# A change to a kernel

A Trainium2 kernel in raw Bass. Each change is traced through the code before it is run; then its result is given, and at the end why.

## The inputs

The reference program's inputs, by name, type and shape:

~~~text
x: float32 [2, 512, 1024]
ctx_4096: float32 [2, 1024, 1024]
L0_attn_Wqkv: float32 [1024, 768]
L0_attn_bqkv: float32 [768]
L0_attn_Wo: float32 [256, 1024]
L0_attn_bo: float32 [1024]
L0_xattn_x1_scale: float32 [1]
L0_xattn_x1_zp: float32 [1]
L0_xattn_x2_scale: float32 [1]
L0_xattn_x2_zp: float32 [1]
L0_ffn_c1_w: float32 [16, 1024]
L0_ffn_c2_w: float32 [3584, 16]
L0_ffn_w1: float32 [3584, 1024]
L0_ffn_w2t: float32 [3584, 1024]
~~~

## The kernel

This version passes the check below. Parts that the changes do not touch are left out, as marked.

~~~python
from contextlib import ExitStack
import concourse.bass as bass
from concourse import mybir
P = 128
F32 = mybir.dt.float32
F32R = mybir.dt.float32r
BF16 = mybir.dt.bfloat16
ALU = mybir.AluOpType
ACT = mybir.ActivationFunctionType
AX = mybir.AxisListType
KB = 1024
BANK = 512
# ... lines 13 to 15 left out
WARM = 44
PICK_STEP = 2.0 ** 120
ROUND = 12582912.0
QMAX = 255.0
CENTRE = 128.0
def job_order():
    both = lambda kind, a: [(kind, a, 0), (kind, a, 1)]
    jobs = both("T1", 0) + both("T1", 1) + both("T1", 2) + [("V", 0, 0)] + both("T1", 3)
    jobs += [("V", 0, 1), ("Q", 0, 0), ("R", 0), ("Q", 0, 1), ("R", 1), ("Q", 0, 2), ("Q", 0, 3), ("V", 1, 0)]
    jobs += [("S", 0, i) for i in range(4)]
    jobs += [("Q", 1, c) for c in range(4)] + [("V", 1, 1)]
    jobs += [("PT", 0, i) for i in range(4)] + [("S", 1, i) for i in range(4)] + both("O", 0)
    jobs += [("PT", 1, i) for i in range(4)]
    jobs += both("WO", 0) + both("WO", 1) + both("O", 1)
    for t in range(2, 6):
        jobs += both("WO", t)
    jobs += both("CB", 0) + both("WO", 6) + both("XA", 0) + both("CB", 1) + both("WO", 7) + both("XA", 1)
    for t in range(2, 7):
        jobs += both("XA", t)
    jobs += both("T3", 0) + both("T3", 1) + both("XA", 7)
    for t in range(2, 6):
        jobs += both("T3", t)
    jobs += [("U", 0)] + both("T3", 6) + both("T3", 7)
    return jobs
JOBS = job_order()
NJ = len(JOBS)
PLAIN = 1
FIRST_ORDER = [(0, 0), (1, 0), (0, 1), (1, 1)]
FAST_ORDER = [(0, 0), (1, 1), (0, 1), (1, 0)]
C_BANK = {(0, 0): 4, (0, 1): 2, (1, 1): 1, (1, 0): 0}
FIRST_C_BANK = {(0, 0): 5, (1, 0): 0, (0, 1): 1, (1, 1): 2}
FIRST_BANKS = [3, 4, 5, 1, 2, 0, 3, 4, 5, 1, 2, 0, 3, 4, 5, 1]
UNIT_BANKS = [5, 3, 4, 1, 2, 0, 5, 3, 4, 1, 2, 0, 5, 3, 4, 1]
SUMS = ("u2", "u4", "c11", "u7", "v22", "c22", "c12", "c21")
PRODS, MASKED = 3, 3
SUMMED = [(t, h) for t in range(4, 8) for h in range(2)]
T_CUTS = [(1, 0), (2, 0), (1, 1), (2, 1), (3, 0), (3, 1), (4, 0), (4, 1)]
CHAINS = [(0, 0, 1), (0, 1, 1), (0, 2, 2), (0, 4, 4), (1, 0, 2), (1, 2, 2), (1, 4, 2), (1, 6, 2), (2, 0, 2), (2, 2, 2), (2, 4, 2), (2, 6, 2)]
W_ORDER = (2, 0, 1)
VAR_ORDER = [(1, t) for t in range(7)] + [(2, 0), (1, 7)] + [(2, t) for t in range(1, 8)]
HI_KINDS = ("T1", "Q", "V", "PT", "O", "T3")
def nth(*job):
    return JOBS.index(job)
def last_in(b):
    return max(n for n in range(NJ) if n % RING == b)
def nth_hi(*job):
    return sum(j[0] in HI_KINDS for j in JOBS[:nth(*job)])
def nth_chain(rnd, t):
    return next(n for n, (r, first, count) in enumerate(CHAINS) if r == rnd and first <= t < first + count)
def decoder_layer(nc, x_in, xT_in, ctx_in, wqkv, bqk, bv, wo, bo, s1, z1, s2, z2, c1, c2, w1, w2, out):
    D = x_in.shape[2]
    NT = x_in.shape[0]
    NB = 2
    TB = NT // NB
    KD = D // P
    HD = wqkv.shape[3]
    DC = HD // P
    RANK = c1.shape[2]
    SLOTS = P // RANK
    BLK = 64
    NG = c2.shape[0]
    GH = c2.shape[2]
    GJ = GH // P
    SB = TB * P
    PAIRS = NT // 2
    SCALE = 1.0 / 16.0
    assert (D, NT, HD, GH, SB, HD ** 0.5) == (1024, 8, 256, BANK // 2, BANK, 1 / SCALE)
    base = (nc.sbuf_base + 31) // 32 * 32
    def at(name, kb, shape, dt):
        t = nc.alloc_sbuf_tensor_at(name, shape, dt, offset=base + int(kb * KB))
# ... lines 86 to 121 left out
    H = KD // 2
# ... lines 123 to 134 left out
    T_raw = {n: at(f"T{n}_raw", kb, [P, H, SB], F32) for n, kb in ((1, 104), (2, 128), (3, 120), (4, 128))}
    B11_raw = at("B11_raw", 120, [P, H, SB], F32)
# ... lines 137 to 180 left out
    with ExitStack() as ctx:
        banks = ctx.enter_context(nc.psum_tensor("bank", [P, 8 * BANK], F32))
        bank = [banks[:, i * BANK:(i + 1) * BANK] for i in range(8)]
# ... lines 184 to 210 left out
        bank_free = sem("bank_free")
# ... lines 212 to 250 left out
        A_hi_done = sem("A_hi_done")
        A_lo_done = sem("A_lo_done")
# ... lines 253 to 257 left out
        T_summing = sem("T_summing")
# ... lines 259 to 285 left out
        def nth_var(rnd, t):
            return VAR_ORDER.index((rnd, t))
# ... lines 288 to 291 left out
        def cuts_before(g):
            if isinstance(g, int) and g < PLAIN:
                return 4 * g
            return (g - PLAIN) * 7 + 4 * PLAIN
        def fast(g, per, n):
            return (g - PLAIN) * per + (n + 1)
        def summed(g, name):
            return fast(g, len(SUMS), SUMS.index(name))
        def c_order(g):
            return FIRST_ORDER if isinstance(g, int) and g == 0 else FAST_ORDER
        def tile_order(g):
            first = isinstance(g, int) and g == 0
            return list(range(NT)) if first else list(range(TB, NT)) + list(range(TB))
        def c_bank(g, r, b):
            first = isinstance(g, int) and g == 0
            return (FIRST_C_BANK if first else C_BANK)[r, b]
        def unit_banks(g):
            return FIRST_BANKS if isinstance(g, int) and g == 0 else UNIT_BANKS
# ... lines 310 to 313 left out
        B11, B12, B21, B22 = xT_block(0, 0), xT_block(0, 1), xT_block(1, 0), xT_block(1, 1)
# ... lines 315 to 322 left out
        def tokens(half):
            return slice(2 * P * half, 2 * P * (half + 1))
        block = ctx.enter_context(nc.Block())
        @block.sync
        def _(sp):
# ... lines 328 to 381 left out
            def turn_mask(g, n):
                sp.wait_ge(pick_ready, g * PAIRS + (n + 1))
                sp.sem_inc(turning, 1)
                half = slice(2 * (n % 2), 2 * (n % 2) + 2)
                sp.dma_start_transpose(mask_T[n // 2][:, half, :, :].rearrange("p t r m -> p (t r) m"),
# ... lines 387 to 416 left out
        def _(pool):
# ... lines 418 to 421 left out
            for n, i in enumerate(W_ORDER):
                for h in range(2):
# ... lines 424 to 428 left out
                    nc.gpsimd.tensor_tensor(W_lo[:, i, k, :], W_raw[:, i, k, :], W_hi[:, i, k, :].bitcast(F32),
                                            ALU.subtract).then_inc(W_lo_done, 1)
            pool.wait_ge(bias_loaded, 48)
            def add_bo(*tiles):
                for t in tiles:
# ... lines 434 to 437 left out
                    nc.gpsimd.tensor_tensor(x[:, t, :], x[:, t, :], bo_b[:, :], ALU.add).then_inc(bo_added, 1)
            def lo_xT(p):
                for h in range(2):
                    pool.wait_ge(xT_hi_done, 2 * p + h + 1)
                    at_pair = token_pair(p, h)
                    nc.gpsimd.tensor_tensor(xT_lo[1][at_pair], xT_raw[at_pair], xT_hi[1][at_pair].bitcast(F32),
                                            ALU.subtract).then_inc(xT_lo_done, 1)
# ... lines 445 to 449 left out
            def add_q2(b, i):
# ... lines 451 to 458 left out
                add = q2_sum[b][:, :].bitcast(F32) if i > 1 else q2[b][:, 0, :]
                nc.gpsimd.tensor_tensor(q2_sum[b][:, :], add, q2[b][:, i, :],
                                        ALU.add).then_inc(q2_summed if i == KD - 1 else summing, 1)
            def cut_Wo():
                pool.wait_ge(Wo_hi_done, 1)
                nc.gpsimd.tensor_tensor(Wo_lo[:, :, :], Wo_raw[:, :, :], Wo_hi[:, :, :].bitcast(F32),
                                        ALU.subtract).then_inc(Wo_lo_done, 1)
            def convert_ctx(*tiles):
                for i in tiles:
# ... lines 468 to 470 left out
                    nc.gpsimd.tensor_scalar(q2[i // KD][:, i % KD, :], ctx_slot[i % 4], -(ROUND + CENTRE), 1.0,
                                            ALU.add, ALU.mult).then_inc(q2_done, 1)
            convert_ctx(0, 1)
            add_bo(6)
            convert_ctx(2, 3)
            add_bo(7)
            convert_ctx(4, 5, 6, 7)
            add_q2(0, 1)
            convert_ctx(8, 9, 10, 11)
            add_q2(0, 2)
            add_q2(0, 3)
            convert_ctx(12, 13, 14)
            add_q2(0, 4)
            convert_ctx(15)
            cut_Wo()
            add_q2(0, 5)
            add_q2(0, 6)
            add_q2(0, 7)
            pool.wait_ge(c1_hi_done, 1)
            odd = c1_cut[:, :, :, :].rearrange("p k (a s) r -> p k a s r", s=2)[:, :, :, 1, :]
            nc.gpsimd.tensor_tensor(odd, c1_wide.to_broadcast([P, KD, SLOTS // 2, RANK]), odd.bitcast(F32),
                                    ALU.subtract).then_inc(c1_done, 1)
            for i in range(1, KD):
                add_q2(1, i)
            def add_corr(t):
                pool.wait_ge(normed, TB + t + 1)
                pool.wait_ge(bank_free, nth("CB", t // TB, 1) + 1)
                nc.gpsimd.tensor_tensor(x[:, t, :], x[:, t, :], corr[:, t // TB, :], ALU.add).then_inc(corr_added, 1)
            def norm3(t):
                pool.wait_ge(rstd_ready, nth_chain(2, t) + 1)
                if t >= 4:
                    pool.wait_ge(mm_done, nth("T3", t - 4, 1) + 1)
                nc.gpsimd.tensor_scalar(xn3[t % 4][:, :], x[:, t, :], rstd[:, t:t + 1], nmr[:, t:t + 1], ALU.mult,
                                        ALU.add).then_inc(normed3, 1)
            def lo_A(g, i, raw, hi, lo):
                pool.wait_ge(A_hi_done, cuts_before(g) + (i + 1))
                nc.gpsimd.tensor_tensor(lo[:, :, :], raw[:, :, :], hi[:, :, :].bitcast(F32), ALU.subtract).then_inc(A_lo_done, 1)
            def lo_w2(g, j):
                pool.wait_ge(w2_hi_done, g * GJ + (j + 1))
                nc.gpsimd.tensor_tensor(w2_lo[:, j, :], w2_raw[:, j, :], w2_hi[:, j, :].bitcast(F32), ALU.subtract).then_inc(w2_lo_done, 1)
            def plain_lo(g, i):
                lo_A(g, i, raws[i], (slot0, slot1, slot2, cut_tmp)[i], (lo_A11, lo_r12, lo_r21, lo_r22)[i])
            steps = [0]
            def T_step(dst, a, b, op, part):
                a, b = (v[:, :, part].bitcast(F32) for v in (a, b))
# ... lines 516 to 524 stand in the diff
                T_step(T_raw[4], B21[0], T_raw[2], ALU.subtract, tokens(half))
                T_step(T_raw[4], T_raw[4], B21[1], ALU.add, tokens(half))
            def lo_T(n, half):
                pool.wait_ge(T_hi_done, T_CUTS.index((n, half)) + 1)
                m = tokens(half)
                nc.gpsimd.tensor_tensor(T_lo[n][:, :, m], T_raw[n][:, :, m], T_hi[n][:, :, m].bitcast(F32),
                                        ALU.subtract).then_inc(T_lo_done, 1)
            plain_lo(0, 0)
            for t in range(NT):
                add_corr(t)
            nc.gpsimd.iota(order[:, :], pattern=[[-1, BLK]], base=BLK, channel_multiplier=0,
                           allow_small_or_imprecise_dtypes=True).then_inc(order_counted, 1)
            pool.wait_ge(order_counted, 1)
            nc.gpsimd.tensor_scalar(order[:, :], order[:, :], PICK_STEP, 0.0, ALU.mult, ALU.add).then_inc(order_ready, 1)
            def lo_c2(g):
                if g == 0:
                    pool.wait_ge(A_lo_done, 2)
                else:
                    pool.wait_ge(T_summing, steps[0])
                pool.wait_ge(c2_hi_done, g + 1)
                half = slice(P // 2, P)
                nc.gpsimd.tensor_tensor(c2_stack[half, :], c2_raw[half, :], c2_stack[half, :].bitcast(F32),
                                        ALU.subtract).then_inc(c2_done, 1)
                pool.wait_ge(c2_done, g + 1)
            for t in range(6):
                norm3(t)
            plain_lo(0, 1)
            lo_c2(0)
            for t in range(6, NT):
                norm3(t)
            plain_lo(0, 2)
# ... lines 556 to 562 stand in the diff
            lo_w2(0, 1)
            pool.wait_ge(bank_free, NJ)
            lo_T(1, 1)
            lo_T(2, 1)
            sum_T3(0)
            sum_T3(1)
            lo_c2(1)
            sum_T4(0)
            sum_T4(1)
            lo_T(3, 0)
            lo_T(3, 1)
            lo_T(4, 0)
            lo_T(4, 1)
            def combine(g, n, dst, a, b, op):
                nc.gpsimd.tensor_tensor(dst[:, :, :], a[:, :, :], b[:, :, :], op).then_inc(comb_done, 1)
                pool.wait_ge(comb_done, fast(g, 4, n))
            def add_mask(g, dst, part, r, b):
                for n in range(2):
                    pool.wait_ge(mask_loaded[2 * b + n], (g - PLAIN) * 16 + 16)
                nc.gpsimd.tensor_tensor(by_tile(dst), by_tile(part), mask_of(r, b), ALU.add).then_inc(masked, 1)
            with pool.Fori(PLAIN, NG) as g:
                pool.wait_ge(r_loaded[2], g * 16 + 16)
                pool.wait_ge(r_loaded[3], g * 16 + 16)
                combine(g, 0, tmp, r21, r22, ALU.add)
                lo_A(g, 0, r11, slot0, lo_A11)
                lo_A(g, 1, tmp, slot1, lo_S1)
                combine(g, 1, tmp, tmp, r11, ALU.subtract)
                combine(g, 2, r21, r11, r21, ALU.subtract)
                pool.wait_ge(r_loaded[1], g * 16 + 16)
                combine(g, 3, r11, r12, tmp, ALU.subtract)
                lo_A(g, 2, tmp, slot2, cut_tmp)
                lo_A(g, 3, r12, slot0, lo_r12)
# ... lines 595 to 606 left out
        def _(act):
# ... lines 608 to 610 left out
                if on_act(rnd, t):
                    act.wait_ge(var_done, nth_var(rnd, s.stop - 1) + 1)
                else:
                    act.wait_ge(mv_done, s.stop)
                nc.scalar.activation(sdev[:, s], var[rnd][:, s] if on_act(rnd, t) else mv[:, s, 1], ACT.Sqrt, bias=eps,
                                     scale=4.0).then_inc(sdev_ready, 1)
            def variance(rnd, t):
                n = nth_var(rnd, t)
                act.wait_ge(mean_ready, n + 1)
                if n >= 2:
                    act.wait_ge(var_done, n - 1)
                nc.scalar.activation(spread[:, n % 2, :], x[:, t, :], ACT.Square, bias=mean32[rnd][:, t:t + 1],
                                     scale=1.0 / 32.0, accum_out=var[rnd][:, t:t + 1]).then_inc(var_done, 1)
            def norm(rnd, t):
                act.wait_ge(rstd_ready, nth_chain(rnd, t) + 1)
                if rnd == 0 and t >= 2:
                    act.wait_ge(mm_done, nth("T1", t - 2, 1) + 1)
                if rnd == 1 and t < 2:
                    act.wait_ge(q2_done, 2 * KD - 1 + t)
                if rnd == 1 and t >= 2:
                    act.wait_ge(q1_done, t - 1)
                dst = xn[:, t % 2, :]
                mul, add = (qmul, qadd) if rnd == 1 else (rstd, nmr)
                func = ACT.Relu if rnd == 1 else ACT.Identity
                nc.scalar.activation(dst, x[:, t, :], func, bias=add[:, t:t + 1],
                                     scale=mul[:, t:t + 1]).then_inc(normed, 1)
            def hi_T(rnd, t, h):
                job = ("T1" if rnd == 0 else "T3", t, h)
                act.wait_ge(mm_done, nth(*job) + 1)
                nc.scalar.activation(
                    xT_hi[t // TB][:, 4 * h:4 * h + 4, (t % TB) * P:(t % TB + 1) * P],
                    job_bank(*job)[:, :].rearrange("p (k m) -> p k m", k=4), ACT.Copy).then_inc(hi_done, 1)
            def hi_first(t):
                hi_T(2, t, 0)
                hi_T(2, t, 1)
                nc.scalar.activation(B11_raw[:, :, t * P:(t + 1) * P],
                                     job_bank("T3", t, 0)[:, :].rearrange("p (k m) -> p k m", k=4),
                                     ACT.Copy).then_inc(B11_copied, 1)
            def hi_xT(p):
                for h in range(2):
                    if h == 0:
                        act.wait_ge(xT_normed, p + 1)
                    else:
                        act.wait_ge(bank_free, nth("R", p) + 1)
                    at_pair = token_pair(p, h)
                    nc.scalar.activation(xT_hi[1][at_pair], xT_raw[at_pair], ACT.Copy).then_inc(xT_hi_done, 1)
            def hi_W(i, h):
                act.wait_ge(W_loaded[i][h], 16)
                k = slice(h * KD // 2, (h + 1) * KD // 2)
                nc.scalar.activation(W_hi[:, i, k, :], W_raw[:, i, k, :], ACT.Copy).then_inc(W_hi_done, 1)
            def hi_Q(b, c):
                act.wait_ge(mm_done, nth("Q", b, c) + 1)
                if b == 0 and c == 0:
                    act.wait_ge(bias_loaded, 48)
                dst = (q_hi if c < DC else k_hi)[b]
                nc.scalar.activation(dst[:, c % DC, :], job_bank("Q", b, c)[:, :], ACT.Identity,
                                     bias=bqk_s[:, c:c + 1], scale=1.0).then_inc(hi_done, 1)
            def hi_V(b, i):
                act.wait_ge(vbias_added, 2 * b + i + 1)
                if (b, i) == (1, 0):
                    act.wait_ge(W_lo_done, 6)
                if (b, i) == (0, 0):
                    for s, pv in enumerate(value_halves(0, 0)):
                        last = nc.scalar.activation(v_hi[0][:, s, :], pv, ACT.Copy)
                    last.then_inc(hi_done, 1)
                    return
                nc.scalar.activation(v_hi[b][:, 2 * i:2 * i + 2, :],
                                     job_bank("V", b, i)[:, :].rearrange("p (t d) -> p t d", t=2),
                                     ACT.Copy).then_inc(hi_done, 1)
            def exp(b, i):
                n = b * TB + i
                act.wait_ge(nbias_ready, n + 1)
# ... lines 683 to 692 left out
                                     ACT.Copy).then_inc(hi_done, 1)
            def hi_O(b, c):
                act.wait_ge(mm_done, nth("O", b, c) + 1)
                nc.scalar.activation(oT_hi[b][:, c, :], job_bank("O", b, c)[:, :], ACT.Copy).then_inc(hi_done, 1)
            def scale_ctx(i):
                act.wait_ge(ctx_loaded[i % 4], 16 * (i // 4 + 1))
                nc.scalar.activation(ctx_slot[i % 4], ctx_slot[i % 4], ACT.Relu, bias=qp[:, 3:4],
                                     scale=inv2).then_inc(ctx_scaled, 1)
            def centre_q1(t):
                act.wait_ge(q1_rounded, t + 1)
                if t == 0:
                    act.wait_ge(uncentre_ready, 1)
                if t == 3:
                    act.wait_ge(c1_done, 1)
                if t >= 4:
                    act.wait_ge(q1T_loaded[t % 4], 16 * (t // 4))
                nc.scalar.activation(q1[:, t % 4, :], xn[:, t % 2, :], ACT.Identity, bias=uncentre, scale=1.0,
                                     accum_out=q1_sum[:, t:t + 1]).then_inc(q1_done, 1)
            def hi_A(g, i, src, slot):
                nc.scalar.activation(slot[:, :, :], src[:, :, :], ACT.Copy).then_inc(A_hi_done, 1)
            def plain_hi(g, i):
                if i == 0:
                    act.wait_ge(mm_done, nth("O", 1, 1) + 1)
                act.wait_ge(r_loaded[i], 16 * g + 16)
                hi_A(g, i, raws[i], (slot0, slot1, slot2, cut_tmp)[i])
            def hi_w2(g, j):
                act.wait_ge(w2_loaded[j], g * 16 + 16)
                if isinstance(g, int) and g == 0:
                    act.wait_ge(mm_done, nth("XA", NT - 1, 1) + 1)
                nc.scalar.activation(w2_hi[:, j, :], w2_raw[:, j, :], ACT.Copy).then_inc(w2_hi_done, 1)
            def hi_T_sum(n, half):
# ... lines 724 to 738 stand in the diff
            def copy_p1(g):
                act.wait_ge(prod_done, fast(g, PRODS, 0))
                nc.scalar.activation(p1, bank[0][:, :], ACT.Copy).then_inc(p1_copied, 1)
            def hi_u(b):
                if b == 0:
                    act.wait_ge(mm_done, nth("U", 0) + 1)
                else:
                    act.wait_ge(u1_done, 1)
                nc.scalar.activation(u_stack[:, b * SB:(b + 1) * SB], u_bank[b][:, :], ACT.Copy).then_inc(u_hi_done, 1)
            def hi_c2(g):
                act.wait_ge(c2_loaded, (g + 1) * 16 * SLOTS)
                nc.scalar.activation(c2_stack[:, :], c2_raw[:, :], ACT.Copy).then_inc(c2_hi_done, 1)
            def row_biases():
                nc.scalar.activation(rowbias[:, :], q1_sum[:, :], ACT.Identity, bias=rb_add,
                                     scale=rb_mul).then_inc(rowbias_ready, 1)
            def hi_h(g, r, b):
                if isinstance(g, int) and g < PLAIN:
                    act.wait_ge(hid_done, 4 * g + c_order(g).index((r, b)) + 1)
                else:
                    act.wait_ge(sum_done, summed(g, f"c{r + 1}{b + 1}"))
                    if (r, b) == (1, 1):
                        act.wait_ge(masked, fast(g, MASKED, 1))
                nc.scalar.activation(h_hi[:, r, b * SB:(b + 1) * SB], bank[c_bank(g, r, b)][:, :],
                                     ACT.Relu).then_inc(h_hi_done, 1)
            def both(f, *a):
                f(*a, 0)
                f(*a, 1)
            act.wait_ge(eps_ready, 1)
            nc.scalar.activation(eps_root, eps, ACT.Sqrt).then_inc(root_table, 1)
            roots(0, 0)
            roots(0, 1)
            norm(0, 0)
            norm(0, 1)
            both(hi_T, 0, 0)
            hi_W(W_ORDER[0], 1)
            both(hi_T, 0, 1)
# ... lines 775 to 778 left out
            both(hi_T, 0, 2)
            hi_W(W_ORDER[1], 1)
            hi_V(0, 0)
            both(hi_T, 0, 3)
# ... lines 783 to 825 left out
            nc.scalar.activation(c1_cut[:, :, :, :], c1_wide.to_broadcast([P, KD, SLOTS, RANK]),
                                 ACT.Copy).then_inc(c1_hi_done, 1)
            variance(1, 0)
            variance(1, 1)
            hi_O(1, 0)
            roots(1, 0)
            hi_O(1, 1)
            norm(1, 0)
            norm(1, 1)
            centre_q1(0)
            variance(1, 2)
            centre_q1(1)
            variance(1, 3)
            roots(1, 2)
            plain_hi(0, 0)
            variance(1, 4)
            norm(1, 2)
            norm(1, 3)
            variance(1, 5)
            roots(1, 4)
            centre_q1(2)
            centre_q1(3)
            variance(1, 6)
            norm(1, 4)
            norm(1, 5)
            variance(2, 0)
            variance(1, 7)
            roots(1, 6)
            centre_q1(4)
            norm(1, 6)
            centre_q1(5)
            variance(2, 1)
            roots(2, 0)
            norm(1, 7)
            centre_q1(6)
            centre_q1(7)
            variance(2, 2)
            variance(2, 3)
            roots(2, 2)
            variance(2, 4)
            variance(2, 5)
            roots(2, 4)
            hi_first(0)
            hi_first(1)
            variance(2, 6)
            plain_hi(0, 1)
            hi_c2(0)
            hi_first(2)
            hi_first(3)
            both(hi_T, 2, 4)
            both(hi_T, 2, 5)
            variance(2, 7)
            roots(2, 6)
            hi_u(0)
# ... lines 880 to 891 stand in the diff
            hi_h(0, *FIRST_ORDER[0])
            hi_h(0, *FIRST_ORDER[1])
            act.wait_ge(score_done, PAIRS)
            hi_c2(1)
            hi_h(0, *FIRST_ORDER[2])
            hi_h(0, *FIRST_ORDER[3])
            both(hi_T_sum, 3)
            both(hi_T_sum, 4)
            with act.Fori(PLAIN, NG) as g:
                act.wait_ge(hid_done, g * 4)
                act.wait_ge(r_loaded[0], g * 16 + 16)
                hi_A(g, 0, r11, slot0)
                act.wait_ge(comb_done, fast(g, 4, 0))
                hi_A(g, 1, tmp, slot1)
                act.wait_ge(comb_done, fast(g, 4, 1))
                hi_A(g, 2, tmp, slot2)
                copy_p1(g)
                act.wait_ge(r_loaded[1], g * 16 + 16)
                hi_A(g, 3, r12, slot0)
                hi_w2(g, 0)
                act.wait_ge(prod_done, fast(g, PRODS, 1))
                act.wait_ge(comb_done, fast(g, 4, 2))
                hi_A(g, 4, r21, slot1)
                hi_w2(g, 1)
                act.wait_ge(prod_done, fast(g, PRODS, 2))
                act.wait_ge(comb_done, fast(g, 4, 3))
                hi_A(g, 5, r11, slot2)
                hi_h(g, 0, 0)
                act.wait_ge(r_loaded[3], g * 16 + 16)
                hi_A(g, 6, r22, slot0)
                for c in FAST_ORDER[1:]:
# ... lines 923 to 927 left out
        def _(dve):
# ... lines 929 to 933 left out
            def free(ins):
                ins.then_inc(bank_free, 1)
            def stats_of(t, kind=None):
                for n in range(2):
                    if kind:
                        dve.wait_ge(bank_free, nth(kind, t, n) + 1)
# ... lines 940 to 942 left out
            def mean_of(rnd, kind, t):
                dve.wait_ge(bank_free, nth(kind, t, 1) + 1)
                nc.vector.tensor_scalar(mean32[rnd][:, t:t + 1], row_sum[rnd][:, t:t + 1], -1.0 / (32 * D), None,
                                        ALU.mult).then_inc(mean_ready, 1)
            def norm_scale(rnd, t):
                n = nth_chain(rnd, t)
                s = slice(t, t + CHAINS[n][2])
                mean, minus, variances = mv[:, s, 0], -1.0, mv[:, s, 1]
                if on_act(rnd, t):
                    mean, minus, variances = mean32[rnd][:, s], 32.0, var[rnd][:, s]
                dve.wait_ge(sdev_ready, n + 1)
                link(nc.vector.reciprocal(rinv[:, s], sdev[:, s]))
                link(nc.vector.scalar_tensor_tensor(newt[:, s], variances, EPS, rinv[:, s], ALU.add, ALU.mult))
                link(nc.vector.scalar_tensor_tensor(root[:, s], sdev[:, s], 0.25, newt[:, s], ALU.mult, ALU.add))
                link(nc.vector.reciprocal(rstd_ps[:, s], root[:, s]))
                if rnd == 1:
                    nc.vector.tensor_scalar(qmul[:, s], rstd_ps[:, s], inv1, None, ALU.mult)
                    link(nc.vector.scalar_tensor_tensor(nmr_ps[:, s], mean, minus, rstd_ps[:, s], ALU.mult, ALU.mult))
                    nc.vector.tensor_scalar(qadd[:, s], nmr_ps[:, s], inv1, qp[:, 1:2], ALU.mult,
                                            ALU.add).then_inc(rstd_ready, 1)
                else:
                    nc.vector.reciprocal(rstd[:, s], root[:, s])
                    nc.vector.scalar_tensor_tensor(nmr[:, s], mean, minus, rstd_ps[:, s], ALU.mult,
                                                   ALU.mult).then_inc(rstd_ready, 1)
            def lo_T(rnd, t, halves=(0, 1)):
                for h in halves:
                    job = ("T1" if rnd == 0 else "T3", t, h)
                    dve.wait_ge(hi_done, nth_hi(*job) + 1)
                    k, m = slice(4 * h, 4 * h + 4), slice((t % TB) * P, (t % TB + 1) * P)
                    if rnd == 2 and t < TB and h == 0:
                        dve.wait_ge(B11_copied, t + 1)
                    ins = nc.vector.tensor_tensor(
                        xT_lo[t // TB][:, k, m], job_bank(*job)[:, :].rearrange("p (k m) -> p k m", k=4),
                        xT_hi[t // TB][:, k, m].bitcast(F32), ALU.subtract)
                    if rnd == 2 and (t, h) in SUMMED:
                        ins.then_inc(late_lo_done, 1)
                    else:
                        free(ins)
# ... lines 981 to 987 stand in the diff
                free(nc.vector.tensor_tensor(T_raw[2][:, :, m], job_bank("T3", t, 1)[:, :].rearrange("p (k m) -> p k m", k=4),
                                             T_raw[1][:, :, m], ALU.subtract))
            def norm_xT(p):
                dve.wait_ge(mm_done, nth("R", p) + 1)
                dve.wait_ge(xT_loaded, 16)
                row = job_bank("R", p)[:, :].rearrange("p (s o m) -> p s o m", s=2, o=1)
                scale, shift = (row[:, s].to_broadcast([P, 4, 2 * P]) for s in range(2))
                for h in range(2):
                    part = xT_raw[token_pair(p, h)]
                    link(nc.vector.tensor_tensor(part, part, scale, ALU.mult))
                    last = nc.vector.tensor_tensor(part, part, shift, ALU.add)
                    if h == 0:
                        last.then_inc(xT_normed, 1)
                free(last)
            def lo_Q(b, c):
                dve.wait_ge(hi_done, nth_hi("Q", b, c) + 1)
                hi, lo = (q_hi, q_lo) if c < DC else (k_hi, k_lo)
                free(nc.vector.scalar_tensor_tensor(
                    lo[b][:, c % DC, :], job_bank("Q", b, c)[:, :], bqk_s[:, c:c + 1],
                    hi[b][:, c % DC, :].bitcast(F32), ALU.add, ALU.subtract))
            def lo_V(b, i):
                dve.wait_ge(mm_done, nth("V", b, i) + 1)
                if (b, i) == (0, 0):
                    for pv in value_halves(0, 0):
                        last = nc.vector.tensor_tensor(pv, pv, bv_b[:, :], ALU.add)
                    last.then_inc(vbias_added, 1)
                    dve.wait_ge(hi_done, nth_hi("V", 0, 0) + 1)
                    for s, pv in enumerate(value_halves(0, 0)):
                        last = nc.vector.tensor_tensor(v_lo[0][:, s, :], pv, v_hi[0][:, s, :].bitcast(F32), ALU.subtract)
                    free(last)
                    return
                pv = job_bank("V", b, i)[:, :].rearrange("p (t d) -> p t d", t=2)
                nc.vector.tensor_tensor(
                    pv, pv, bv_b[:, :].rearrange("p (o d) -> p o d", o=1).to_broadcast([P, 2, HD]),
                    ALU.add).then_inc(vbias_added, 1)
                dve.wait_ge(hi_done, nth_hi("V", b, i) + 1)
                free(nc.vector.tensor_tensor(v_lo[b][:, 2 * i:2 * i + 2, :], pv,
                                             v_hi[b][:, 2 * i:2 * i + 2, :].bitcast(F32), ALU.subtract))
# ... lines 1026 to 1037 left out
            def lo_PT(b, i):
                dve.wait_ge(hi_done, nth_hi("PT", b, i) + 1)
                m = slice(i * P, (i + 1) * P)
                free(nc.vector.tensor_tensor(pT_lo[:, :, m],
                                             job_bank("PT", b, i)[:, :].rearrange("p (k m) -> p k m", k=TB),
                                             pT_hi[:, :, m].bitcast(F32), ALU.subtract))
            def lo_O(b, c):
                dve.wait_ge(hi_done, nth_hi("O", b, c) + 1)
                free(nc.vector.tensor_tensor(oT_lo[b][:, c, :], job_bank("O", b, c)[:, :],
                                             oT_hi[b][:, c, :].bitcast(F32), ALU.subtract))
            def add_WO(t):
                dve.wait_ge(bo_added, t + 1)
                dve.wait_ge(mm_done, nth("WO", t, 1) + 1)
                if on_act(1, t):
                    nc.vector.scalar_tensor_tensor(x[:, t, :], job_pair("WO", t), pinv[:, t:t + 1], x[:, t, :], ALU.mult,
                                                   ALU.add, accum_out=row_sum[1][:, t:t + 1]).then_inc(bank_free, 2)
                    mean_of(1, "WO", t)
                else:
                    nc.vector.scalar_tensor_tensor(x[:, t, :], job_pair("WO", t), pinv[:, t:t + 1], x[:, t, :], ALU.mult,
                                                   ALU.add).then_inc(bank_free, 2)
            def round_ctx(i):
                r = ctx_slot[i % 4]
                dve.wait_ge(ctx_scaled, i + 1)
                nc.vector.tensor_scalar(r, r, QMAX, ROUND, ALU.min, ALU.add).then_inc(ctx_rounded, 1)
            def round_q1(t):
                r = xn[:, t % 2, :]
                dve.wait_ge(normed, TB + t + 1)
                nc.vector.tensor_scalar(r, r, QMAX, ROUND, ALU.min, ALU.add).then_inc(q1_rounded, 1)
# ... lines 1066 to 1070 left out
            def add_XA(t):
                dve.wait_ge(corr_added, t + 1)
                dve.wait_ge(mm_done, nth("XA", t, 1) + 1)
                nc.vector.scalar_tensor_tensor(x[:, t, :], job_pair("XA", t), s12, x[:, t, :], ALU.mult, ALU.add,
                                               accum_out=row_sum[2][:, t:t + 1]).then_inc(bank_free, 2)
                mean_of(2, "XA", t)
            def lo_u(b):
                dve.wait_ge(u_hi_done, b + 1)
                for q in (1, 3):
                    quarter = slice(32 * q, 32 * q + 32)
                    lo = u_stack[quarter, b * SB:(b + 1) * SB]
                    ins = nc.vector.tensor_tensor(lo, u_bank[b][quarter, :], lo.bitcast(F32), ALU.subtract)
# ... lines 1083 to 1086 left out
            def cut_c2(g, off=0):
                dve.wait_ge(c2_loaded, g * (16 * SLOTS) + 16 * SLOTS)
                half = slice(P // 2, P)
                link(nc.vector.tensor_copy(c2_stack[:, :], c2_raw[:, :]), off)
                nc.vector.tensor_tensor(c2_stack[half, :], c2_raw[half, :], c2_stack[half, :].bitcast(F32),
                                        ALU.subtract).then_inc(c2_done, 1)
            def pick_first(g, n, off=0):
                i = n
                sc = score_bank[n % 2][:, :].rearrange("p (b w) -> p b w", w=BLK)
                plain = isinstance(g, int) and g < PLAIN
# ... lines 1097 to 1109 left out
                elif not plain and not (isinstance(g, int) and g == PLAIN):
                    dve.wait_ge(mask_loaded[n + 2], (g - PLAIN) * 16)
                nc.vector.tensor_tensor(pk, sc, first, ALU.subtract).then_inc(pick_ready, 1)
            def lo_h(g, r, b):
                dve.wait_ge(h_hi_done, g * 4 + (c_order(g).index((r, b)) + 1))
                s = slice(b * SB, (b + 1) * SB)
                nc.vector.scalar_tensor_tensor(h_lo[:, r, s], bank[c_bank(g, r, b)][:, :], 0.0,
                                               h_hi[:, r, s].bitcast(F32), ALU.max, ALU.subtract).then_inc(h_lo_done, 1)
            def add_sum(dst, src, part):
                return nc.vector.tensor_tensor(dst, bank[src][:, :], part, ALU.add).then_inc(sum_done, 1)
# ... lines 1120 to 1139 left out
            def make_c22(g):
# ... lines 1141 to 1143 left out
                nc.vector.tensor_tensor(by_tile(bank[1][:, :]), by_tile(bank[1][:, :]), mask_of(1, 1),
                                        ALU.add).then_inc(sum_done, 1)
# ... lines 1146 to 1149 left out
            def add_unit(g, p):
# ... lines 1151 to 1153 left out
                if isinstance(g, int) and g == 0:
# ... lines 1155 to 1157 left out
                    nc.vector.scalar_tensor_tensor(x[:, t, c], bank[unit_banks(g)[p]][:, :], rowbias[:, t:t + 1],
                                                   x[:, t, c], ALU.add, ALU.add).then_inc(unit_added, 1)
                else:
                    nc.vector.tensor_tensor(x[:, t, c], bank[unit_banks(g)[p]][:, :], x[:, t, c],
                                            ALU.add).then_inc(unit_added, 1)
# ... lines 1163 to 1196 left out
            nc.vector.tensor_scalar(d1, qp[:, 1:2], -1.0, CENTRE, ALU.mult, ALU.add)
            link(nc.vector.tensor_scalar(d2, qp[:, 3:4], -1.0, CENTRE, ALU.mult, ALU.add))
# ... lines 1199 to 1224 left out
            nc.vector.tensor_scalar(ones_r[:, :], id_f[:, :], 0.0, 1.0, ALU.mult, ALU.add).then_inc(ones_r_ready, 1)
# ... lines 1226 to 1237 left out
            add_WO(3)
            add_WO(4)
            norm_scale(1, 2)
            add_WO(5)
            copy_CB(0)
            round_q1(2)
            add_WO(6)
            round_q1(3)
            add_XA(0)
            norm_scale(1, 4)
            copy_CB(1)
            add_WO(7)
            round_q1(4)
            norm_scale(1, 6)
            add_XA(1)
            round_q1(5)
            round_q1(6)
            add_XA(2)
            round_q1(7)
            add_XA(3)
            add_XA(4)
            norm_scale(2, 0)
            add_XA(5)
            norm_scale(2, 2)
            add_XA(6)
            norm_scale(2, 4)
            lo_T(2, 0)
            lo_T(2, 1)
            add_XA(7)
            lo_T(2, 2)
            lo_T(2, 3)
# ... lines 1269 to 1276 stand in the diff
            lo_T(2, 6)
            lo_T(2, 7)
            for t in (6, 7):
                make_T1(t)
                make_T2(t)
            pick_first(0, 1)
            lo_u(1)
            lo_h(0, 0, 0)
            lo_h(0, 1, 0)
            pick_first(0, 2)
            pick_first(0, 3)
            lo_h(0, 0, 1)
            lo_h(0, 1, 1)
            def unit_sums(g, off=0):
                pick_first(g + 1, 0, off)
                for p in range(4):
                    add_unit(g, p)
                pick_first(g + 1, 1, off)
                for p in range(4, NU):
                    add_unit(g, p)
                pick_first(g + 1, 2, off)
                pick_first(g + 1, 3, off)
            def fast_start(g):
                make_u2(g)
                make_u4(g)
            def fast_rest(g):
                make_c11(g)
                lo_h(g, 0, 0)
                make_u7(g)
                make_v22(g)
                make_c22(g)
# ... lines 1308 to 1328 left out
            for n in range(2):
                c = slice(BANK + n * GH, BANK + (n + 1) * GH)
                dve.wait_ge(unit_done, NG * NU + n)
                nc.vector.tensor_tensor(x[:, t, c], bank[unit_banks(NG - 1)[NU - 1 - 4 * n]][:, 0:GH], x[:, t, c],
                                        ALU.add).then_inc(unit_added, 1)
        @block.tensor
        def _(pe):
            def take_bank(*job):
                n = nth(*job)
                if n >= RING:
                    pe.wait_ge(bank_free, n - RING + 1)
            def made(*job):
                pe.wait_ge(bank_free, nth(*job) + 1)
# ... lines 1342 to 1348 left out
            def transpose_norm(rnd, t):
# ... lines 1350 to 1353 left out
                for h in range(2):
                    job = ("T1" if rnd == 0 else "T3", t, h)
# ... lines 1356 to 1396 left out
            def project_qk(b, c):
                take_bank("Q", b, c)
                if b == 0:
                    pe.wait_ge(W_lo_done, 2 * W_ORDER.index(c // DC) + 2)
# ... lines 1401 to 1475 left out
            def rank_projection(b):
                if b == 0:
                    take_bank("U", 0)
                else:
                    pe.wait_ge(bank_free, last_in(U1_BANK) + 1)
                if b == 0:
                    pe.wait_ge(c1_done, 1)
                for part in (xT_hi, xT_lo):
                    if part is xT_hi:
                        pe.wait_ge(hi_done, nth_hi("T3", TB * b + 3, 1) + 1)
                    elif b == 0:
                        made("T3", TB - 1, 1)
# ... lines 1488 to 1494 left out
            def score_pair(g, n):
                if n == 0:
                    pe.wait_ge(c2_done, g + 1)
                if isinstance(g, int) and g == 0:
                    if n == 0:
                        pe.wait_ge(u_stacked, 1)
                        pe.wait_ge(bank_free, nth("U", 0) + 1)
# ... lines 1502 to 1527 left out
            def hidden_bank(g, b):
                if isinstance(g, int) and g == 0 and JOBS[last_in(b)] == ("T3", 5, 1):
                    pe.wait_ge(late_lo_done, SUMMED.index((5, 1)) + 1)
                elif isinstance(g, int) and g == 0:
                    pe.wait_ge(bank_free, last_in(b) + 1)
# ... lines 1533 to 1535 left out
            def plain_hidden(g, r, b, between=lambda n: None):
                dst = bank[c_bank(g, r, b)][:, :]
                hidden_bank(g, c_bank(g, r, b))
                for a in range(2):
                    i = 2 * r + a
                    pe.wait_ge(A_lo_done, cuts_before(g) + i + 1)
                    product(dst, (slot0, slot1, slot2, cut_tmp)[i], (lo_A11, lo_r12, lo_r21, lo_r22)[i], xT_block(a, b),
                            a == 0, False, lambda k: between(H * a + k))
            def fast_hidden(g):
                def cut_ready(i):
                    pe.wait_ge(A_lo_done, cuts_before(g) + (i + 1))
# ... lines 1547 to 1551 left out
                pe.wait_ge(T_lo_done, T_CUTS.index((1, 1)) + 1)
# ... lines 1553 to 1555 left out
                pe.wait_ge(T_lo_done, T_CUTS.index((2, 1)) + 1)
# ... lines 1557 to 1562 left out
                pe.wait_ge(T_lo_done, T_CUTS.index((3, 1)) + 1)
# ... lines 1564 to 1566 left out
                product(bank[2][:, :], slot2, lo_r11, B22, True, True).then_inc(hid_done, 1)
                cut_ready(6)
                pe.wait_ge(T_lo_done, T_CUTS.index((4, 1)) + 1)
                pe.wait_ge(p1_copied, fast(g, 1, 0))
                product(bank[0][:, :], slot0, lo_r22, (T_hi[4], T_lo[4]), True, True).then_inc(hid_done, 1)
            def take_unit_bank(g, p):
# ... lines 1573 to 1577 left out
                elif b in [c_bank(g, *c) for c in c_order(g)]:
                    pe.wait_ge(h_lo_done, g * 4 + ([c_bank(g, *c) for c in c_order(g)].index(b) + 1))
                elif b == 3 and not (isinstance(g, int) and g < PLAIN):
# ... lines 1581 to 1585 left out
            def outputs(g, last_group=False):
                for p in range(NU):
                    t, n = tile_order(g)[p // 2], p % 2
                    if p % NT == 0:
                        first_half = isinstance(g, int) and g == 0
# ... lines 1591 to 1607 left out
                    if not last_group and p in (1, 4, 9, 13):
                        score_pair(g + 1, (1, 4, 9, 13).index(p))
# ... lines 1610 to 1688 left out
    B, S, D = x.shape
# ... lines 1690 to 1716 left out
~~~

## The check

Each version is built for the chip and then run in the instruction-level simulator with its race detector on. The run must end, and the outputs must be finite and agree with the reference within bounds. A version can fail by a data race, a semaphore race, a deadlock, NaN or inf, wrong values, a read of memory that it has not written, or a refusal by the build. The simulator fills memory that was never written with NaN and refuses most reads of bytes that still belong to an earlier tile.

## Change 1, to the kernel above

~~~diff
--- before.py
+++ after.py
@@ -516,9 +516,6 @@
                 nc.gpsimd.tensor_tensor(dst[:, :, part], a, b, op).then_inc(T_summing, 1)
                 steps[0] += 1
                 pool.wait_ge(T_summing, steps[0])
-            def sum_T2(half):
-                T_step(T_raw[2], B22[0], T_raw[1], ALU.subtract, tokens(half))
-                T_step(T_raw[2], T_raw[2], B22[1], ALU.add, tokens(half))
             def sum_T3(half):
                 T_step(T_raw[3], T_raw[2], B11_raw, ALU.subtract, tokens(half))
             def sum_T4(half):
@@ -556,7 +553,6 @@
             plain_lo(0, 3)
             pool.wait_ge(mm_done, nth("XA", NT - 1, 1) + 1)
             pool.wait_ge(bank_free, nth("T3", 5, 1) + 1)
-            sum_T2(0)
             lo_T(1, 0)
             lo_T(2, 0)
             lo_w2(0, 0)
@@ -724,15 +720,12 @@
                 if n == 1:
                     act.wait_ge(bank_free, nth("T3", 5 + 2 * half, 0) + 1)
                 elif n == 2:
-                    if half == 0:
-                        act.wait_ge(T_summing, 2)
-                    else:
-                        act.wait_ge(bank_free, NJ)
+                    act.wait_ge(bank_free, nth("T3", 5 + 2 * half, 1) + 1)
                 elif n == 3:
-                    act.wait_ge(T_summing, 3 + half)
+                    act.wait_ge(T_summing, 1 + half)
                     act.wait_ge(hid_done, 4 * PLAIN)
                 else:
-                    act.wait_ge(T_summing, 6 + 2 * half)
+                    act.wait_ge(T_summing, 4 + 2 * half)
                     act.wait_ge(T_lo_done, T_CUTS.index((3, half)) + 1)
                 m = tokens(half)
                 nc.scalar.activation(T_hi[n][:, :, m], T_raw[n][:, :, m], ACT.Copy).then_inc(T_hi_done, 1)
@@ -880,12 +873,12 @@
             plain_hi(0, 2)
             plain_hi(0, 3)
             hi_T_sum(1, 0)
+            hi_T_sum(2, 0)
             row_biases()
             both(hi_T, 2, 6)
             both(hi_T, 2, 7)
             hi_w2(0, 0)
             hi_w2(0, 1)
-            hi_T_sum(2, 0)
             hi_T_sum(1, 1)
             hi_T_sum(2, 1)
             hi_u(1)
@@ -981,7 +974,7 @@
             def make_T1(t):
                 m = slice((t - TB) * P, (t - TB + 1) * P)
                 nc.vector.tensor_tensor(T_raw[1][:, :, m], job_bank("T3", t, 0)[:, :].rearrange("p (k m) -> p k m", k=4),
-                                        B11_raw[:, :, m], ALU.subtract).then_inc(bank_free, 2 if t < 6 else 1)
+                                        B11_raw[:, :, m], ALU.subtract).then_inc(bank_free, 1)
             def make_T2(t):
                 m = slice((t - TB) * P, (t - TB + 1) * P)
                 dve.wait_ge(bank_free, nth("T3", t, 0) + 1)
@@ -1269,8 +1262,9 @@
             lo_T(2, 4)
             lo_T(2, 5)
             norm_scale(2, 6)
-            make_T1(4)
-            make_T1(5)
+            for t in (4, 5):
+                make_T1(t)
+                make_T2(t)
             lo_u(0)
             dve.wait_ge(order_ready, 1)
             pick_first(0, 0)
~~~

### Trace

1. The diff, hunk by hunk:
- `sum_T2` is deleted from the pool (two `T_summing` increments, `T_raw[2]` tokens 0..255).
- The call `sum_T2(0)` is removed; the waits on `mm_done` and `bank_free` before it stay.
- `hi_T_sum`: n=2 now waits `bank_free` at `nth("T3", 5 + 2 * half, 1) + 1`; n=3 waits `T_summing` 1+half; n=4 waits 4+2*half.
- ACT order: `hi_T_sum(2, 0)` moves up to just after `hi_T_sum(1, 0)`.
- `make_T1` always increments `bank_free` by 1.
- DVE: `make_T1(t); make_T2(t)` for t = 4, 5. `make_T2` now also reads the PSUM banks of T3(4,1) and T3(5,1).

2. Job numbers. The T1 block with its two V jobs and the eight jobs after V(0,0)/T1(3) give 17. S gives 21. Q and V give 26. PT, S and O give 36, PT gives 40. WO0, WO1 and O1 give 46, and WO2..5 give 54. The CB/WO/XA group gives 66, XA2..6 gives 76, and T3(0), T3(1), XA(7) give 82. T3(2..5) gives 90, U gives 91, and T3(6), T3(7) give 95. So NJ=95, T3(4,0)=86, T3(4,1)=87, T3(5,0)=88, T3(5,1)=89, U=90, and T3(6,0)..T3(7,1)=91..94.

3. Does `T_summing` still count right? The steps are now sum_T3(0)=1, sum_T3(1)=2, sum_T4(0)=3,4 and sum_T4(1)=5,6. The ACT waits are 1, 2 for n=3 and 4, 6 for n=4. Each names the last step of its half. `steps[0]` in `lo_c2(1)` is 2 on the pool, again its own last step. The printed users agree.

4. Does `bank_free` keep its count and can `make_T2` hang? Before `make_T1(4)` the count is 86. `make_T1(4)` gives 87, and `make_T2(4)` waits for `nth("T3", 4, 0) + 1` = 87, then gives 88. `make_T1(5)` gives 89; `make_T2(5)` waits for 89 and gives 90. `lo_u(0)` is the next job to free, 91. The last trip, `make_T2(7)`, gives 95=NJ. The total is unchanged and no DVE wait depends on a later instruction. The read of `T_raw[1]` follows a completion wait, which is needed because the Trainium skill's VectorE page says the DRAIN does not make a same-engine read-after-write safe.

5. ACT waits. `hi_T_sum(1, 0)` waits for 89, now reached exactly by `make_T1(5)`. `hi_T_sum(2, 0)` waits for 90, reached by `make_T2(5)`. `hi_T_sum(2, 1)` waits for 94+1=95. The order (1,0), (2,0), (1,1), (2,1) matches `T_CUTS`, so `T_hi_done` indices in the pool's `lo_T` stay right. No cycle: DVE reaches 90 without any ACT work later than `hi_T(2, 5)` in the printed order, apart from `roots(2, 6)`, which also stands before `hi_T_sum(1, 0)`.

6. Are the values right? T3(t,1) for t≥4 holds the second block of rows for tokens 4..7, the data of B22. The old sum was B22 hi minus T1 plus B22 lo; the new one is bank minus T1. The same quantity, and legal: one PSUM input, one SBUF input, fp32.

7. Destination timing. `T_raw[2]` is at 128 KB, 8 KiB, next to B11/T3 at 120 and clear of T1 at 104. It is now written without the pool having passed `plain_lo(0, 3)`. `T_hi[2]` is also written earlier. The other tenants of 128..136 and the address of `T_hi[2]` are in left-out lines, so no finding is drawn. The wait on XA(7,1) is not lost: jobs up to 89 in PE order include it, and matmuls complete in program order.

8. Source timing: who may overwrite the banks that `make_T2(4)` and `make_T2(5)` read? Bank of T3(4,1): job 87's ring successor waits through `take_bank`. With six ring banks (RING's line is left out; the tables use banks 0..5), successor 93 waits for `bank_free` 93-6+1=88, given by `make_T2(4)`. That bank is closed.

9. Bank of T3(5,1): job 89, 89 % 6 = 5, and 89+6=95 is past the last job. Its next user is therefore a hidden product. `FIRST_C_BANK[(0, 0)]` is 5, and (0,0) is the first of `FIRST_ORDER`. `plain_hidden` calls `hidden_bank(g, 5)`, whose first branch applies: `JOBS[last_in(b)] == ("T3", 5, 1)`, so the PE executes `pe.wait_ge(late_lo_done, SUMMED.index((5, 1)) + 1)`. SUMMED is (4,0),(4,1),(5,0),(5,1), so the wait is for 4. It does not wait for `bank_free` 90.

10. What does `late_lo_done` ≥ 4 prove? It is incremented by `ins.then_inc(late_lo_done, 1)` in `lo_T(2, 4)` and `lo_T(2, 5)`; the fourth is the lo read of T3(5,1). In the old code that was the last reader of bank 5, as B22 for half 0 came from SBUF. Now DVE executes `lo_T(2, 5)`, `norm_scale(2, 6)`, `make_T1(4)`, `make_T2(4)`, `make_T1(5)`, and only then `make_T2(5)`, which reads `job_bank("T3", 5, 1)`. The PE is released five blocks of DVE work too early.

11. Is the PE held by something else before the (0,0) product? Its other printed waits are `A_lo_done` ≥ 1 and ≥ 2. These come from `plain_lo(0, 0)` and `plain_lo(0, 1)`, the latter after `norm3(5)`, neither tied to `make_T2(5)`. Its moving data are token columns 0..511, cut by `lo_T(2, 0..3)`. If all T3 transposes preceded it, T3(7,1) would wait for `bank_free` 94-6+1=89, which is `make_T1(5)`, still one short of `make_T2(5)`'s 90. So even that order does not close the race.

12. Could `score_pair(0, 0)` stand in front? It waits for `nth("U", 0) + 1` = 91, which would cover 90. Its place in the PE stream is left out. However, `plain_hidden` has a `between` hook, and the special `late_lo_done` branch would be pointless if a `bank_free` 91 wait already preceded the first hidden product. That points to the product starting before. The order cannot be proved from printed lines, but nothing printed orders it the safe way.

13. Consequence. A TensorE write into bank 5 and a VectorE read of bank 5 are unordered. The Trainium skill's PSUM page says two engines on one bank and quadrant at once raise a collision, and that the bank must be guarded by semaphore. Should the product land first, T2 for tokens 128..255 is also wrong, but the race detector meets the unordered pair sooner. All waits are still satisfiable, so a hang does not come first.

14. Weighing: counts, order of cuts and values close in steps 3 to 6. The fault is `make_T2(5)` as a new last reader of T3(5,1)'s bank, while `hidden_bank` waits only for the lo cut. The forecast is a data race on PSUM bank 5; the remaining doubt is the unseen PE order and the unseen SBUF addresses.

Verdict before the run: it fails with a data race (chance of passing: 9 in 100).

### Result

The version failed with a data race.

~~~text
PsumBankConflict: PSUM bank conflict (core 0): DVE READ(bank) and the earlier PE WRITE(bank) both use PSUM bank 5, partitions 0-31, and nothing orders them: the earlier instruction is PE instruction #901 and engine DVE is only synchronized with PE instructions through #872.
Prior Instruction I-3170 :  PE Matmult wait:S[A_lo_done]>=2 out=[dt.float32@bank_set+2560:[[4096, 128], [1, 512]]] in=[dt.float32r@xT_hi0_50_set+2048:[[4096, 128], [1, 512]], dt.float32r@slot1_115_set:[[512, 128], [1, 128]]] start_tensor_calc=False stop_tensor_calc=False tile_size=(128, 128) tile_position=(0, 0) 
Current Instruction I-1663 : DVE TensorTensor wait:S[bank_free]>=89 out=[dt.float32@T2_raw_123_set+128:[[2048, 128], [512, 4], [1, 128]]] in=[dt.float32@bank_set+2560:[[4096, 128], [1, 512]], dt.float32@T1_raw_122_set+128:[[2048, 128], [512, 4], [1, 128]]] op=AluOpType.subtract  update:S[bank_free]++1
~~~

## Trying a fix

Steps 8 to 10 found it. Bank 5 in the message is T3(5,1)'s; DVE's reader I-1663 is `make_T2(5)`, waiting for `bank_free` 89, and PE's #901, I-3170, belongs to the first hidden product. `hidden_bank` must await `bank_free` 90, its ordinary branch; step 8 closes T3(4,1).

~~~diff
--- before.py
+++ after.py
@@ -1521,7 +1521,5 @@
                 last.then_inc(hid_done, 1)
             def hidden_bank(g, b):
-                if isinstance(g, int) and g == 0 and JOBS[last_in(b)] == ("T3", 5, 1):
-                    pe.wait_ge(late_lo_done, SUMMED.index((5, 1)) + 1)
-                elif isinstance(g, int) and g == 0:
+                if isinstance(g, int) and g == 0:
                     pe.wait_ge(bank_free, last_in(b) + 1)
                 else:
~~~

For bank 5 `last_in(b) + 1` is 90, the count that `make_T2(5)` completes, so the product follows every reader of the bank. The printed DVE work before that count needs no hidden product, so a deadlock is unlikely. The larger risk is a hidden second fault: `T_raw[2]` and `T_hi[2]` are written earlier than before, and their neighbours in SBUF stand in left-out lines. Chance of passing: 77 in 100.

The patched version passed the check.

The pass confirms that counting `make_T2(5)` removes the conflict, and that the earlier writes of `T_raw[2]` and `T_hi[2]` raise nothing else in the check; the patched version was not run on a chip. It cures the fault and keeps T2 on DVE. Given up is the hidden product's early start behind `late_lo_done`. That step 8 closes T3(4,1) rests on `RING`, which is left out.

## Why change 1 failed

The Trainium skill's PSUM page gives the rule: a bank shared by two engines is guarded by semaphore, so its next writer must wait for its last reader. Before the change that reader was `lo_T(2, 5)`, because `sum_T2(0)` took its data from `B22` in SBUF, and `late_lo_done` counted it.

A chip would be exposed too: an overlap can raise `PSUM_COLLISION`, and a late read takes hidden sums as B22 (not run).

The trace in hindsight. The forecast was right; steps 9 and 10 decided it.

One statement in step 9 is false: `SUMMED` has eight entries, (4,0) to (7,1), not four. The index of (5,1) is still 3, so the wait for 4 stands. Step 2 counts V(0,1) twice in its words: the T1 block holds one V job, V(0,0), and its nine jobs with the eight after them give 17, so the numbers stand. Step 5 leaves out `variance(2, 7)`, which stands between `hi_T(2, 5)` and `roots(2, 6)` and is needed before 90 as well; it too precedes `hi_T_sum(1, 0)`, so no cycle follows. Step 7 places all other tenants of 128..136 in left-out lines, but `T_raw[4]` is printed at 128; only the later `sum_T4` writes it.

The failing run settles the bank, for which step 8 had to assume RING, and shows the missing order that step 12 could only infer. The patched version's pass bears out what the try said: no DVE wait up to 90 needs a hidden product. It also met no conflict in the simulator over the addresses that step 7 left open, though any tenants of 128..136 besides `T_raw[2]` and `T_raw[4]`, and the place of `T_hi[2]`, are still in left-out lines. Step 4's 91 from `lo_u(0)` rested on left-out lines too.

To carry over. When a change gives a PSUM bank a new, later reader, find the next instruction of another engine on the same bank and quadrants and check that some wait, directly or through a chain of waits, puts it after that reader, especially where a special-case semaphore replaces the usual `bank_free` count.
